# Decoder layer with self-attention, masked cross-attention and a routed expert layer

A Trainium2 kernel in raw Bass, and a series of changes to it. Each change is traced through the code, then its result is given.

The kernel runs self-attention, then masked cross-attention over 6656 padded keys, then a routed expert layer with layer norms, for 1024 queries and 16 heads taken in eight groups of two. For each group PE writes scores into the PSUM banks `SR`, DVE folds them into row maxima, and SP carries the negated, split maxima into rows of `Qs`. PE then computes score columns in `ST`, ACT takes `Exp` into `prob`, PE accumulates the values in `O`, and DVE copies and normalises the result through `osb` and `M`. The row-maximum work of the next group is interleaved with the columns of the current one. Every handover between engines is an explicit semaphore count, and cross-attention uses a pair count `n` that is read at run time from `steer`.

## The inputs

The reference program's inputs, by name, type and shape:

~~~text
x: float32 [1, 1024, 128]
ctx_1024: float32 [1, 6404, 128]
mask_SxS2_ik0: int32 [1024, 6404]
L0_attn_Wq: float32 [128, 128]
L0_attn_bq: float32 [128]
L0_attn_Wk: float32 [128, 8]
L0_attn_bk: float32 [8]
L0_attn_Wv: float32 [128, 8]
L0_attn_bv: float32 [8]
L0_attn_Wo: float32 [128, 128]
L0_attn_bo: float32 [128]
L0_xattn_Wq: float32 [128, 128]
L0_xattn_bq: float32 [128]
L0_xattn_Wk: float32 [128, 128]
L0_xattn_bk: float32 [128]
L0_xattn_Wv: float32 [128, 128]
L0_xattn_bv: float32 [128]
L0_xattn_Wo: float32 [128, 128]
L0_xattn_bo: float32 [128]
L0_ffn_router_w: float32 [8, 128]
L0_ffn_router_b: float32 [8]
L0_ffn_expert_w: float32 [8, 128, 128]
L0_ffn_expert_b: float32 [8, 128]
~~~

## The kernel

This version passes the check below. Parts that the changes do not touch are left out, as marked.

~~~python
from contextlib import ExitStack
from functools import partial
import concourse.bass as bass
from concourse import mybir
F32 = mybir.dt.float32
BF16 = mybir.dt.bfloat16
I32 = mybir.dt.int32
U8 = mybir.dt.uint8
ALU = mybir.AluOpType
ACT = mybir.ActivationFunctionType
AX = mybir.AxisListType
ds = bass.ds
P = 128
D = 128
Q = 1024
QT = Q // P
HEADS = 16
DH = D // HEADS
GH = 2
NG = HEADS // GH
KEYS = 6404
PAIR = 256
NP = -(-KEYS // PAIR)
KPAD = NP * PAIR
FRONT = KPAD - KEYS
NB = KPAD // P
SELF_PAIRS = Q // PAIR
MIN_PAIRS = 3
SPLIT = 3
SROWS = SPLIT * SPLIT * DH
PEN = SROWS
MAXROW = SROWS + 1
KR = MAXROW + SPLIT
CH = GH * PAIR // P
NBANK = GH * QT * PAIR // 512
E = 8
EPS = 1e-5
SCALE = float(DH) ** -0.5
PENALTY = -(2.0 ** 100)
VW = DH + 1
def decoder_layer(nc, t, out):
    ctx = ExitStack()
    with ctx:
        def sb(name, shape, dt=F32):
            return ctx.enter_context(nc.sbuf_tensor(name, shape, dt))
        def ps(name, shape):
            return ctx.enter_context(nc.psum_tensor(name, shape, F32))
        def sem(name):
            return ctx.enter_context(nc.semaphore(name))
        def dram(name, shape, dt):
            return nc.dram_tensor(name, shape, dt, kind="Internal").ap()
# ... lines 52 to 115 left out
        acc8 = Kx[:, 2, 0, KPAD // 2:KPAD].bitcast(U8)
        acc = Kx[:, 2, 1, :]
        we = Kx[:, 0, :, :].rearrange("p h k -> p (h k)")[:, 0:2 * E * D].bitcast(F32) \
            .rearrange("p (e o) -> p e o", e=E)
        qd = dram("qd", [SPLIT, D, Q], BF16)
        ksd = dram("ksd", [SPLIT * DH, Q], BF16)
        kd = dram("kd", [HEADS, SPLIT * DH, KPAD], BF16)
        tail = dram("tail", [1 + SPLIT, KPAD], BF16)
        ST = [ps(f"ST{n}", [P, Q]) for n in range(2)]
        SR = [ps(f"SR{n}", [P, 512]) for n in range(2)]
        O = ps("O", [P, 512])
        M = ps("M", [P, 512])
        sems = {n_: sem(n_) for n_ in (
            "in_x in_w cst0 cst q_out k_out k_in krow s_k_ready s_k_ev s_k_parts s_v_ready vs_ones vs_made "
            "mask_in0 mask_in1 mask_used mask_added mask_counts counted flags flag_sums steered pen_made "
            "ctx_in x_k_ready x_k_ev x_k_parts kd_out x_v_ready vf_made vx_made kx_in0 kx_in1 kx_in2 "
            "v_staged grow_in grow_ready grow_free gcol_in gcol_ready gcol_free dve_chain "
            "passed bo2 logits shifted router_exp coef coefT coefT_copied y_all y_bias f_res f_var f_std "
            "out_done stored").split()}
        for a_ in "sx":
            for n_ in ("q_ready q_parts q_in row_ready row_free mx mx_turned mx_copied mx_chain mx_parts "
                       "max_in0 max_in1 col_ready exp pv o_copied o_turned rden normed aT aT_copied y res "
                       "var std x xT xT_copied").split():
                sems[f"{a_}_{n_}"] = sem(f"{a_}_{n_}")
        def S(name):
            return sems[name]
        block = ctx.enter_context(nc.Block())
        def kstack(a, g, rows, hh, start, size):
            if a == "s":
                return Kself[0:rows, ds(start, size)]
            return Kx[0:rows, g % 3, hh, ds(start, size)]
        def loop(eng, start, end):
            if isinstance(end, int):
                yield from range(start, end)
            else:
                with eng.Fori(start, end) as i:
                    yield i
        def at(eng, value):
            return value if isinstance(value, int) else eng.snap(value)
        def wait_count(eng, semaphore, value):
            eng.wait_ge(semaphore, value)
            eng.sem_inc(S("passed"), 1)
        def pe_attention(pe, a, n, n1, general):
            rows_r = SROWS if a == "s" else SROWS + 1
            def row_bank(g, U, i, j):
                pe.wait_ge(S(a + "_row_free"), U * NBANK + (j + 1))
                hh = j // (NBANK // GH)
                for r in range(2):
                    qt = 2 * (j % (NBANK // GH)) + r
                    o = SR[j % 2][:, r * PAIR:(r + 1) * PAIR]
                    mm = nc.tensor.matmul(o, Qs[0:rows_r, GH * g + hh, qt * P:(qt + 1) * P],
                                          kstack(a, g, rows_r, hh, i * PAIR, PAIR),
                                          start=True, stop=not general, skip_group_check=True)
                    if general:
                        mm = nc.tensor.matmul(o, penI[:, :], grow[:, qt, :], start=False, stop=True,
                                              skip_group_check=True)
                mm.then_inc(S(a + "_row_ready"), 1)
            def row_begin(U):
                if general:
                    pe.wait_ge(S("grow_ready"), U + 1)
            def row_end():
                if general:
                    pe.drain().then_inc(S("grow_free"), 1)
            def column(g, T, i, c):
                b, hh = c // GH, c % GH
                pe.wait_ge(S(a + "_exp"), T * CH + (c + 1))
                if general and c == 0:
                    pe.wait_ge(S("gcol_ready"), T + 1)
                for half in range(2):
                    mm = nc.tensor.matmul(ST[c % 2][:, half * 512:(half + 1) * 512],
                                          kstack(a, g, KR, hh, i * PAIR + b * P, P),
                                          Qs[0:KR, GH * g + hh, half * 512:(half + 1) * 512],
                                          start=True, stop=not general, skip_group_check=True)
                    if general:
                        for qt in range(4 * half, 4 * half + 4):
                            mm = nc.tensor.matmul(ST[c % 2][:, qt * P:(qt + 1) * P],
                                                  gcol[:, qt, b * P:(b + 1) * P], penI[:, :],
                                                  start=False, stop=(qt % 4 == 3),
                                                  skip_group_check=True)
                mm.then_inc(S(a + "_col_ready"), 1)
                if general and c == CH - 1:
                    pe.drain().then_inc(S("gcol_free"), 1)
            def values(T, i, b, back=0):
                pe.wait_ge(S(a + "_exp"), T * CH + (GH * b + GH + 2 - CH * back))
                if a == "x":
                    pe.wait_ge(S("v_staged"), T * 2 + (b + 1 - 2 * back))
                for hh in range(GH):
                    for half in range(2):
                        r = 32 * (2 * hh + half)
                        v = Vs[:, 2 * i + b, :] if a == "s" else vst[:, b, hh, :]
                        mm = nc.tensor.matmul(O[r:r + VW, :], v,
                                              prob[:, GH * b + hh, half * 512:(half + 1) * 512],
                                              start=False, stop=False, skip_group_check=True)
                mm.then_inc(S(a + "_pv"), 1)
            def clear_o(g):
                if g:
                    pe.wait_ge(S(a + "_o_copied"), g)
                nc.tensor.matmul(O[:, :], zrow[:, 0:P], zrow[:, :], start=True, stop=False,
                                 skip_group_check=True)
            def max_turn(g):
                pe.wait_ge(S(a + "_mx"), n1 * (g + 1))
                if g >= 2:
                    pe.wait_ge(S(a + "_normed"), g - 1)
                nc.tensor.transpose(M[0:GH * QT, 0:P], mx[:, g % 2, :], ident[:, :]) \
                    .then_inc(S(a + "_mx_turned"), 1)
            def o_turn(g):
                pe.wait_ge(S(a + "_o_copied"), g + 1)
                pe.wait_ge(S(a + "_mx_copied"), min(g + 2, NG))
                for t_ in range(4):
                    mm = nc.tensor.transpose(M[:, t_ * P:(t_ + 1) * P], osb[:, t_ * P:(t_ + 1) * P],
                                             ident[:, :])
                mm.then_inc(S(a + "_o_turned"), 1)
            def loaded(g):
                if a == "x":
                    pe.wait_ge(S(f"kx_in{g % 3}"), n * (4 * 16 * (g // 3 + 1)))
            loaded(0)
            row_begin(0)
            for j in range(NBANK):
                row_bank(0, 0, 0, j)
            row_end()
            for i in loop(pe, 1, n):
                row_begin(i)
                for j in range(NBANK):
                    row_bank(0, i, i, j)
                row_end()
            loaded(1)
            row_begin(n)
            for j in range(NBANK):
                row_bank(1, n, 0, j)
                if j == 1:
                    max_turn(0)
            row_end()
            for g in range(NG):
                rows = g + 1 < NG
                T0 = at(pe, n * g)
                pe.wait_ge(S(f"{a}_max_in{g % 2}"), 16 * SPLIT * (g // 2 + 1))
                U0 = at(pe, T0 + n + 1)
                if rows:
                    row_begin(U0)
                column(g, T0, 0, 0)
                if rows:
                    row_bank(g + 1, U0, 1, 0), row_bank(g + 1, U0, 1, 1)
                column(g, T0, 0, 1)
                if rows:
                    row_bank(g + 1, U0, 1, 2), row_bank(g + 1, U0, 1, 3)
                column(g, T0, 0, 2)
                clear_o(g)
                if rows:
                    row_bank(g + 1, U0, 1, 4), row_bank(g + 1, U0, 1, 5)
                if g:
                    o_turn(g - 1)
                column(g, T0, 0, 3)
                if rows:
                    row_bank(g + 1, U0, 1, 6), row_bank(g + 1, U0, 1, 7)
                    row_end()
                values(T0, 0, 0)
                for i in loop(pe, 1, n1):
                    T = at(pe, T0 + i)
                    U = at(pe, T + n + 1)
                    if rows:
                        row_begin(U)
                    column(g, T, i, 0)
                    if rows:
                        row_bank(g + 1, U, i + 1, 0), row_bank(g + 1, U, i + 1, 1)
                    column(g, T, i, 1)
                    if rows:
                        row_bank(g + 1, U, i + 1, 2), row_bank(g + 1, U, i + 1, 3)
                    values(T, i - 1 if a == "s" else None, 1, back=1)
                    column(g, T, i, 2)
                    if rows:
                        row_bank(g + 1, U, i + 1, 4), row_bank(g + 1, U, i + 1, 5)
                    column(g, T, i, 3)
                    if rows:
                        row_bank(g + 1, U, i + 1, 6), row_bank(g + 1, U, i + 1, 7)
                        row_end()
                    values(T, i, 0)
                more = g + 2 < NG
                T = at(pe, T0 + n1)
                U = at(pe, T + n + 1)
                if more:
                    loaded(g + 2)
                    row_begin(U)
                column(g, T, n1, 0)
                if more:
                    row_bank(g + 2, U, 0, 0), row_bank(g + 2, U, 0, 1)
                column(g, T, n1, 1)
                if rows:
                    max_turn(g + 1)
                values(T, n1 - 1 if a == "s" else None, 1, back=1)
                column(g, T, n1, 2)
                if more:
                    row_bank(g + 2, U, 0, 2), row_bank(g + 2, U, 0, 3)
                column(g, T, n1, 3)
                if more:
                    row_bank(g + 2, U, 0, 4), row_bank(g + 2, U, 0, 5)
                values(T, n1, 0)
                if more:
                    row_bank(g + 2, U, 0, 6), row_bank(g + 2, U, 0, 7)
                    row_end()
                values(T, n1, 1)
            o_turn(NG - 1)
        def act_attention(act, a, n):
            with act.Fori(0, n * NG) as T:
                for c in range(CH):
                    act.wait_ge(S(a + "_col_ready"), T * CH + (c + 1))
                    if c % GH == 0:
                        act.wait_ge(S(a + "_pv"), T * 2 + (c // GH + 1))
                    nc.scalar.activation(prob[:, c, :], ST[c % 2][:, :], ACT.Exp).then_inc(S(a + "_exp"), 1)
        def dve_attention(dve, a, n, n1):
            parts = [0]
            def row_max(g, U, j, first):
                dve.wait_ge(S(a + "_row_ready"), U * NBANK + (j + 1))
                o = mx[:, g % 2, 2 * j:2 * j + 2] if first else mxt[:, 2 * j:2 * j + 2]
                nc.vector.tensor_reduce(o, SR[j % 2][:, :].rearrange("p (r k) -> p r k", r=2), AX.X,
                                        ALU.max).then_inc(S(a + "_row_free"), 1)
            def row_later(g, U, updates):
                for j in range(NBANK):
                    row_max(g, U, j, False)
                dve.wait_ge(S(a + "_row_free"), U * NBANK + (NBANK + 2))
                nc.vector.tensor_tensor(mx[:, g % 2, :], mx[:, g % 2, :], mxt[:, :], ALU.max) \
                    .then_inc(S(a + "_mx"), 1)
                (dve.wait_ge if a == "s" else partial(wait_count, dve))(S(a + "_mx"), updates)
            def split_max(g):
                def chain(ins):
                    parts[0] += 1
                    ins.then_inc(S(a + "_mx_chain"), 1)
                    dve.wait_ge(S(a + "_mx_chain"), parts[0])
                dve.wait_ge(S(a + "_mx_turned"), g + 1)
                if g:
                    dve.wait_ge(S(f"{a}_max_in{(g - 1) % 2}"), 16 * SPLIT * ((g - 1) // 2 + 1))
                nc.vector.tensor_scalar(negm[:, :], M[0:GH * QT, 0:P], -1.0, None, ALU.mult) \
                    .then_inc(S(a + "_mx_copied"), 1)
                dve.wait_ge(S(a + "_mx_copied"), g + 1)
                chain(nc.vector.tensor_copy(mxp[:, 0, :], negm[:, :]))
                chain(nc.vector.tensor_tensor(negr[:, :], negm[:, :], mxp[:, 0, :], ALU.subtract))
                chain(nc.vector.tensor_copy(mxp[:, 1, :], negr[:, :]))
                chain(nc.vector.tensor_tensor(negm[:, :], negr[:, :], mxp[:, 1, :], ALU.subtract))
                nc.vector.tensor_copy(mxp[:, 2, :], negm[:, :]).then_inc(S(a + "_mx_parts"), 1)
                dve.wait_ge(S(a + "_mx_parts"), g + 1)
            def copy_o(g):
                dve.wait_ge(S(a + "_pv"), n * (2 * (g + 1)) + 2)
                nc.vector.tensor_copy(osb[:, :], O[:, :]).then_inc(S(a + "_o_copied"), 1)
            def normalise(g):
                dve.wait_ge(S(a + "_o_turned"), g + 1)
                o = M[:, :].rearrange("p (t h f r) -> p t h f r", t=4, h=GH, f=2)
                nc.vector.reciprocal(rden[:, :, :], M[:, :].rearrange("p (t s r) -> p t s r", t=4, s=4)
                                     [:, :, :, DH]).then_inc(S(a + "_rden"), 1)
                dve.wait_ge(S(a + "_rden"), g + 1)
                rd = rden[:, :, :].rearrange("p t (h f) -> p t h f", h=GH)
                for hh in range(GH):
                    for half in range(2):
                        h0 = (GH * g + hh) * DH
                        ins = nc.vector.tensor_tensor(
                            attn[:, 4 * half:4 * half + 4, h0:h0 + DH], o[:, :, hh, half, 0:DH],
                            rd[:, :, hh, half].unsqueeze(2).to_broadcast([P, 4, DH]), ALU.mult)
                ins.then_inc(S(a + "_normed"), 1)
            dve.sem_inc(S(a + "_row_free"), 2)
            for j in range(NBANK):
                row_max(0, 0, j, True)
            for i in loop(dve, 1, n):
                row_later(0, i, i)
            for j in range(NBANK):
                row_max(1, n, j, True)
                if j == 1:
                    split_max(0)
            for g in range(NG):
                T0 = at(dve, n * g)
                done = at(dve, n1 * (g + 1))
                if g:
                    copy_o(g - 1)
                if g + 1 < NG:
                    row_later(g + 1, at(dve, T0 + n + 1), done + 1)
                if g:
                    normalise(g - 1)
                if g + 1 < NG:
                    for i in loop(dve, 1, n1):
                        row_later(g + 1, at(dve, T0 + n + 1 + i), done + 1 + i)
                    U = at(dve, T0 + n + n)
                    for j in range(NBANK):
                        if g + 2 < NG:
                            row_max(g + 2, U, j, True)
                        if j == 1:
                            split_max(g + 1)
            copy_o(NG - 1)
            normalise(NG - 1)
        def sp_max_rows(sp, a, g):
            sp.wait_ge(S(a + "_mx_parts"), g + 1)
            for k in range(SPLIT):
                sp.dma_start(Qs[MAXROW + k:MAXROW + k + 1, GH * g:GH * (g + 1), :]
                             .rearrange("o h (t f) -> o (h t) f", f=P),
                             mxp[:, k, :]).then_inc(S(f"{a}_max_in{g % 2}"), 16)
        def split3(e, src, rest, parts, chain):
            chain(e.tensor_copy(parts[0], src))
            chain(e.tensor_tensor(rest, src, parts[0], ALU.subtract))
            chain(e.tensor_copy(parts[1], rest))
            chain(e.tensor_tensor(src, rest, parts[1], ALU.subtract))
            chain(e.tensor_copy(parts[2], src))
        def chainer(eng, name):
            n_ = [0]
            def chain(ins):
                n_[0] += 1
                ins.then_inc(S(name), 1)
                eng.wait_ge(S(name), n_[0])
            return chain
        @block.sync
        def _(sp):
            def load(dst, src, name):
                sp.dma_start(dst, src).then_inc(S(name), 16)
# ... lines 424 to 441 left out
            load(down[:, :], t["countdown"].rearrange("(o f) -> o f", o=1).to_broadcast([P, NP]), "in_w")
            sp.wait_ge(S("cst"), 8)
            for h in range(2):
                load(Kself[PEN:PEN + 1, h * 512:(h + 1) * 512], zrow[0:1, :], "krow")
            for k in range(SPLIT):
                load(tail[1 + k, :].rearrange("(a b) -> a b", a=NB), ones[0:NB, :], "krow")
            def stack_q(a):
                base = {"s": 0, "x": 1}[a]
                for k in range(SPLIT):
                    sp.wait_ge(S(a + "_q_parts"), 2 * k + 1)
                    load(qd[k], qp[:, k, :], "q_out")
                sp.wait_ge(S("q_out"), 48 * (base + 1))
                for k in range(SPLIT):
                    for b in range(SPLIT):
                        r = (k * SPLIT + b) * DH
                        load(Qs[r:r + DH, :, :], qd[k].rearrange("(h d) q -> d h q", d=DH), a + "_q_in")
# ... lines 458 to 464 left out
            for g in range(NG):
                sp_max_rows(sp, "s", g)
            sp.wait_ge(S("steered"), 1)
            p0 = sp.snap(sp.value_load(steer[0:1, 0:1], min_val=0, max_val=NP - MIN_PAIRS))
            n = sp.snap(sp.value_load(steer[0:1, 1:2], min_val=MIN_PAIRS, max_val=NP))
            sp.wait_ge(S("pen_made"), 1)
            load(tail[0, :].rearrange("(a b) -> a b", a=NB), penr[:, :], "krow")
            with sp.Fori(0, n) as i:
                p = sp.snap(nc.s_assert_within(p0 + i, 0, NP - 1))
                wait_count(sp, S("x_v_ready"), i)
                sp.dma_start(ctxs[:, :], t["ctxT"][:, ds(p * PAIR, PAIR)]).then_inc(S("ctx_in"), 16)
                wait_count(sp, S("x_k_parts"), (i + 1) * 5)
                for b in range(SPLIT):
# ... lines 478 to 481 left out
            sp.wait_ge(S("krow"), 16 * (2 + SPLIT + 1))
            def load_k(g):
                if g >= 3:
                    wait_count(sp, S("x_pv"), n * (2 * (g - 2)) + 2)
                with sp.Fori(0, n) as i:
                    p = sp.snap(nc.s_assert_within(p0 + i, 0, NP - 1))
                    for k in range(SPLIT):
                        sp.dma_start(Kx[k * SPLIT * DH:(k + 1) * SPLIT * DH, g % 3, :, ds(i * PAIR, PAIR)],
                                     kd[GH * g:GH * (g + 1), :, ds(i * PAIR, PAIR)].rearrange("h r k -> r h k")) \
                            .then_inc(S(f"kx_in{g % 3}"), 16)
                    sp.dma_start(Kx[PEN:KR, g % 3, :, ds(i * PAIR, PAIR)],
                                 tail[:, ds(p * PAIR, PAIR)].rearrange("r (o k) -> r o k", o=1)
                                 .to_broadcast([1 + SPLIT, GH, PAIR])) \
                        .then_inc(S(f"kx_in{g % 3}"), 16)
            sp.wait_ge(S("counted"), 1)
            for g in range(3):
                load_k(g)
            for g in range(NG):
                sp_max_rows(sp, "x", g)
                if g >= 1 and g + 2 < NG:
                    load_k(g + 2)
            sp.wait_ge(S("x_normed"), NG)
            load(bo[:, :], t["bo_x"].rearrange("(o f) -> o f", o=1).to_broadcast([P, D]), "bo2")
            load(we, t["we"].rearrange("d (e o) -> d e o", e=E), "bo2")
            for q in range(QT):
                sp.wait_ge(S("out_done"), q + 1)
                load(out.rearrange("(t p) d -> p t d", p=P)[:, q, :], attn[:, q, :], "stored")
            sp.wait_ge(S("stored"), 16 * QT)
        @block.gpsimd
        def _(pool):
            g_ = nc.gpsimd
            g_.memset(ident[:, :], 0.0).then_inc(S("cst0"), 1)
            g_.memset(penI[:, :], 0.0).then_inc(S("cst0"), 1)
            g_.memset(real[:, :], 1.0).then_inc(S("cst0"), 1)
            pool.wait_ge(S("cst0"), 3)
            g_.affine_select(out=ident[:, :], in_=ident[:, :], compare_op=ALU.not_equal, fill=1.0, base=0,
                             pattern=[[-1, P]], channel_multiplier=1).then_inc(S("cst"), 1)
            g_.affine_select(out=penI[:, :], in_=penI[:, :], compare_op=ALU.not_equal, fill=PENALTY, base=0,
                             pattern=[[-1, P]], channel_multiplier=1).then_inc(S("cst"), 1)
            g_.affine_select(out=real[:, :], in_=real[:, :], compare_op=ALU.is_ge, fill=0.0, base=-FRONT,
                             pattern=[[P, NB]], channel_multiplier=1).then_inc(S("cst"), 1)
            g_.memset(ones[:, :], 1.0).then_inc(S("cst"), 1)
            g_.memset(zrow[:, :], 0.0).then_inc(S("cst"), 1)
            g_.memset(eps[:, :], EPS).then_inc(S("cst"), 1)
            pool.wait_ge(S("s_k_ev"), 1)
            ch = chainer(pool, "s_k_parts")
            split3(g_, kf8, kr8, [kp8[b] for b in range(SPLIT)], ch)
            half = KPAD // 4
            def load_mask(q):
                if q >= 2:
                    pool.wait_ge(S("mask_used"), 4 * (q - 1))
                pool.dma_start(maskI[q % 2], t["mask"][q * P:(q + 1) * P, :]).then_inc(S(f"mask_in{q % 2}"), 16)
            load_mask(0)
            load_mask(1)
            for q in range(QT):
                pool.wait_ge(S(f"mask_in{q % 2}"), 16 * (q // 2 + 1))
                dst = acc8 if q == 0 else dead8
                for c in range(4):
                    w = slice(c * half, (c + 1) * half)
                    g_.tensor_scalar(dst[:, w], maskI[q % 2][:, w], 0.0, None, ALU.is_equal) \
                        .then_inc(S("mask_used"), 1)
                pool.wait_ge(S("mask_used"), 4 * (q + 1))
                if q:
                    g_.tensor_tensor(acc8.bitcast(I32), acc8.bitcast(I32), dead8.bitcast(I32), ALU.add) \
                        .then_inc(S("mask_added"), 1)
                    pool.wait_ge(S("mask_added"), q)
                if q + 2 < QT:
                    load_mask(q + 2)
# ... lines 550 to 559 left out
                def ch(ins):
                    k[0] += 1
                    ins.then_inc(S("x_k_parts"), 1)
                    wait_count(pool, S("x_k_parts"), c5 + k[0])
                split3(g_, kf[:, :], kr[:, :], [kp[:, b, :] for b in range(SPLIT)], ch)
            def stage_v(g, T, i, b):
                wait_count(pool, S("x_pv"), T * 2 + (b + 1))
                g_.tensor_copy(vst[:, b, :, :], Vx[:, ds(i * 2 + b, 1), GH * g:GH * (g + 1), :]
                               .rearrange("p o h d -> p (o h) d")).then_inc(S("v_staged"), 1)
            def gen_fetch(dst, view, U, i):
                wait_count(pool, S(view + "_free"), U + 1)
                pool.dma_start(gint[:, :, :], t["mask"].rearrange("(t p) k -> p t k", p=P)
                               [:, :, ds(i * PAIR, PAIR)]).then_inc(S(view + "_in"), 16)
                wait_count(pool, S(view + "_in"), U * 16 + 16)
                g_.tensor_scalar(dst[:, :, :], gint[:, :, :], 0.0, None, ALU.is_equal) \
                    .then_inc(S(view + "_ready"), 1)
                wait_count(pool, S(view + "_ready"), U + 1)
# ... lines 577 to 583 left out
                def step(g, T, i, gr, ir):
                    if gen:
                        gen_fetch(gcol, "gcol", T, i)
                        if gr < NG:
                            gen_fetch(grow, "grow", pool.snap(T + n + 1), ir)
                    stage_v(g, T, i, 0)
                    stage_v(g, T, i, 1)
# ... lines 591 to 600 left out
        def layer_norm(dve, a, chain):
            for q in range(QT):
                dve.wait_ge(S(a + "_res"), q + 1)
                chain(nc.vector.bn_stats(stat[:, q, :], x[:, q, :]))
                nc.vector.bn_aggr(mv[:, q, :], stat[:, q, :]).then_inc(S(a + "_var"), 1)
            dve.wait_ge(S(a + "_std"), 1)
            chain(nc.vector.reciprocal(rstd[:, :], rstd[:, :]))
        @block.vector
        def _(dve):
# ... lines 610 to 614 left out
            def scaled_q(a, bq):
                dve.wait_ge(S(a + "_q_ready"), 1)
                dve.wait_ge(S("in_x" if a == "s" else "in_w"), 16 * (7 if a == "s" else 14))
                ch(v.tensor_scalar(qf, ST[0][:, :], bq[:, 0:1], SCALE, ALU.add, ALU.mult))
                n_ = [0]
                def c2(ins):
                    n_[0] += 1
                    ins.then_inc(S(a + "_q_parts"), 1)
                    dve.wait_ge(S(a + "_q_parts"), n_[0])
                split3(v, qf, qr, [qp[:, b, :] for b in range(SPLIT)], c2)
# ... lines 625 to 633 left out
            def project_out(a):
# ... lines 635 to 637 left out
                if a == "x":
                    dve.wait_ge(S("bo2"), 32)
                for q in range(QT):
                    dve.wait_ge(S(a + "_y"), q // 4 + 1)
# ... lines 642 to 648 left out
                v.tensor_copy(xT[:, :], ST[0][:, :]).then_inc(S(a + "_xT_copied"), 1)
            dve.wait_ge(S("counted"), 1)
            ch(v.tensor_copy(cnt[:, :], M[:, 0:NB]))
            ch(v.tensor_scalar(lp[:, 0:NB], cnt[:, :], float(Q), None, ALU.is_lt))
            v.scalar_tensor_tensor(out=lp[:, NB:2 * NB], in0=cnt[:, :], scalar=0.0, in1=lp[:, 0:NB],
                                   op0=ALU.is_gt, op1=ALU.mult).then_inc(S("flags"), 1)
            dve.wait_ge(S("flag_sums"), 1)
            ch(v.tensor_reduce(sm[:, 0, :], M[:, 64:64 + NB].rearrange("p (k b) -> p k b", b=2), AX.X, ALU.max))
            ch(v.tensor_reduce(sc1[:, 1:2], M[:, 64 + NB:64 + 2 * NB], AX.X, ALU.max))
# ... lines 658 to 663 left out
            ch(v.tensor_tensor(sc1[:, 5:6], sc1[:, 3:4], sc1[:, 4:5], ALU.max))
            ch(v.tensor_scalar(sc1[:, 6:7], sc1[:, 5:6], float(NP), None, ALU.mult))
            ch(v.tensor_tensor(sc1[:, 6:7], sc1[:, 6:7], sc1[:, 2:3], ALU.max))
            ch(v.tensor_scalar(sc1[:, 6:7], sc1[:, 6:7], float(MIN_PAIRS), None, ALU.max))
            ch(v.tensor_scalar(sc1[:, 7:8], sc1[:, 6:7], -1.0, float(NP), ALU.mult, ALU.add))
            ch(v.tensor_copy(steer[0:1, 0:1], sc1[0:1, 7:8]))
            ch(v.tensor_copy(steer[0:1, 1:2], sc1[0:1, 6:7]))
            ch(v.tensor_scalar(steer[0:1, 3:4], sc1[0:1, 6:7], -1.0, None, ALU.add))
            v.tensor_copy(steer[0:1, 2:3], sc1[0:1, 5:6]).then_inc(S("steered"), 1)
            ch(v.tensor_scalar(sc1[:, 0:1], sc1[:, 5:6], -PENALTY, PENALTY, ALU.mult, ALU.add))
            v.tensor_scalar(penr[:, :], M[0:NB, 192:192 + P], float(Q), sc1[0:NB, 0:1], ALU.is_equal,
                            ALU.mult).then_inc(S("pen_made"), 1)
            dve.wait_ge(S("pen_made"), 1)
            n = dve.snap(dve.value_load(steer[0:1, 1:2], min_val=MIN_PAIRS, max_val=NP))
            n1 = dve.snap(dve.value_load(steer[0:1, 3:4], min_val=MIN_PAIRS - 1, max_val=NP - 1))
            p0 = dve.snap(dve.value_load(steer[0:1, 0:1], min_val=0, max_val=NP - MIN_PAIRS))
            with dve.Fori(0, n) as i:
                dve.wait_ge(S("x_k_ready"), i + 1)
                dve.wait_ge(S("x_k_parts"), i * 5)
                v.tensor_scalar(kf[:, :], ST[0][:, 0:PAIR], bk_x[:, 0:1], None, ALU.add).then_inc(S("x_k_ev"), 1)
                dve.wait_ge(S("x_v_ready"), i + 1)
                for b in range(2):
# ... lines 686 to 690 left out
                    v.tensor_scalar(dst[:, :, 0:DH], vf[:, b, :].rearrange("p (h d) -> p h d", d=DH),
                                    real[:, ds(blk, 1)], None, ALU.mult).then_inc(S("vx_made"), 1)
                    v.tensor_copy(dst[:, :, DH:DH + 1], real[:, ds(blk, 1)].unsqueeze(1)
                                  .to_broadcast([P, HEADS, 1])).then_inc(S("vx_made"), 1)
# ... lines 695 to 698 left out
            project_out("x")
            dve.wait_ge(S("logits"), 1)
            L = M[:, 0:QT * E].rearrange("p (t e) -> p t e", e=E)
            def bc(a):
                return a.unsqueeze(2).to_broadcast([P, QT, E])
            ch(v.tensor_tensor(lg[:, 0], L, br[:, :].unsqueeze(1).to_broadcast([P, QT, E]), ALU.add))
            ch(v.tensor_reduce(rsm[:, 0, :], lg[:, 0], AX.X, ALU.max))
            ch(v.tensor_tensor(lg[:, 1], lg[:, 0], bc(rsm[:, 0, :]), ALU.subtract))
            v.tensor_tensor(lg[:, 3], lg[:, 0], bc(rsm[:, 0, :]), ALU.is_equal).then_inc(S("shifted"), 1)
            dve.wait_ge(S("shifted"), 1)
            ch(v.tensor_tensor(lg[:, 3], lg[:, 3], down[:, NP - E:NP].unsqueeze(1).to_broadcast([P, QT, E]), ALU.mult))
            ch(v.tensor_reduce(rsm[:, 1, :], lg[:, 3], AX.X, ALU.max))
            ch(v.tensor_tensor(lg[:, 4], lg[:, 3], bc(rsm[:, 1, :]), ALU.is_equal))
            dve.wait_ge(S("router_exp"), 1)
            ch(v.tensor_reduce(rsm[:, 2, :], lg[:, 2], AX.X, ALU.add))
            ch(v.reciprocal(rsm[:, 3, :], rsm[:, 2, :]))
            v.tensor_tensor(lg[:, 5], lg[:, 4], bc(rsm[:, 3, :]), ALU.mult).then_inc(S("coef"), 1)
            dve.wait_ge(S("coef"), 1)
            for q in range(QT):
                dve.wait_ge(S("coefT"), q + 1)
                v.tensor_copy(coefT[:, :], M[0:E, 128:128 + P]).then_inc(S("coefT_copied"), 1)
                dve.wait_ge(S("y_all"), q + 1)
                dve.wait_ge(S("y_bias"), q + 1)
                ch(v.tensor_tensor(x[:, q, :], x[:, q, :], M[:, 256:256 + D], ALU.add))
                for e in range(E):
# ... lines 724 to 726 left out
                    if e + 1 < E:
                        ch(ins)
                ins.then_inc(S("f_res"), 1)
            layer_norm(dve, "f", ch)
            for q in range(QT):
                v.tensor_scalar(attn[:, q, :], x[:, q, :], mv[:, q, 0:1], rstd[:, q:q + 1],
                                ALU.subtract, ALU.mult).then_inc(S("out_done"), 1)
        @block.scalar
        def _(act):
            def std(a):
                act.wait_ge(S(a + "_var"), QT)
                act.wait_ge(S("cst"), 8)
                nc.scalar.activation(rstd[:, :], mv[:, :, 1], ACT.Sqrt, bias=eps[:, 0:1]).then_inc(S(a + "_std"), 1)
            act.sem_inc(S("s_exp"), 2)
            act_attention(act, "s", SELF_PAIRS)
            std("s")
            act.wait_ge(S("steered"), 1)
            n = act.snap(act.value_load(steer[0:1, 1:2], min_val=MIN_PAIRS, max_val=NP))
            act.sem_inc(S("x_exp"), 2)
            act_attention(act, "x", n)
            std("x")
            act.wait_ge(S("shifted"), 1)
            nc.scalar.activation(lg[:, 2], lg[:, 1], ACT.Exp).then_inc(S("router_exp"), 1)
            std("f")
        @block.tensor
        def _(pe):
            mmul = nc.tensor.matmul
            pe.wait_ge(S("in_x"), 16 * 7)
# ... lines 755 to 758 left out
            def project_q(a, w):
                for h in range(2):
                    mm = mmul(ST[0][:, h * 512:(h + 1) * 512], w[:, :], xT[:, h * 512:(h + 1) * 512],
                              start=True, stop=True)
                mm.then_inc(S(a + "_q_ready"), 1)
# ... lines 764 to 766 left out
            mm.then_inc(S("s_v_ready"), 1)
            pe.wait_ge(S("cst"), 8)
            pe.wait_ge(S("in_w"), 16 * 14)
            pe.wait_ge(S("vs_made"), 1)
# ... lines 771 to 774 left out
            pe.wait_ge(S("s_q_parts"), 5)
            pe.sem_inc(S("s_pv"), 2)
            pe_attention(pe, "s", SELF_PAIRS, SELF_PAIRS - 1, False)
            pe.wait_ge(S("s_normed"), NG)
            pe.wait_ge(S("mask_counts"), 1)
            for j in range(NB):
                mm = mmul(M[:, j:j + 1], acc[:, j * P:(j + 1) * P], ones[:, 0:1], start=True, stop=True)
            mm.then_inc(S("counted"), 1)
            pe.wait_ge(S("flags"), 1)
            mmul(M[:, 64:64 + 2 * NB], ones[:, :], lp[:, :], start=True, stop=True)
            nc.tensor.transpose(M[0:NB, 192:192 + P], cnt[:, :], ident[:, :]).then_inc(S("flag_sums"), 1)
            pe.wait_ge(S("steered"), 1)
            n = pe.snap(pe.value_load(steer[0:1, 1:2], min_val=MIN_PAIRS, max_val=NP))
            n1 = pe.snap(pe.value_load(steer[0:1, 3:4], min_val=MIN_PAIRS - 1, max_val=NP - 1))
            general = pe.snap(pe.value_load(steer[0:1, 2:3], min_val=0, max_val=1))
            with pe.Fori(0, n) as i:
                pe.wait_ge(S("ctx_in"), i * 16 + 16)
                pe.wait_ge(S("vx_made"), i * 4)
                mmul(ST[0][:, 0:PAIR], wk_x[:, :], ctxs[:, :], start=True, stop=True).then_inc(S("x_k_ready"), 1)
                for b in range(2):
                    mm = mmul(ST[1][:, b * D:(b + 1) * D], ctxs[:, b * P:(b + 1) * P], wv_x[:, :],
                              start=True, stop=True)
                mm.then_inc(S("x_v_ready"), 1)
            def project_out(a, w):
                pe.wait_ge(S(a + "_normed"), NG)
                if a == "s":
                    pe.wait_ge(S("vx_made"), n * 4)
# ... lines 802 to 824 left out
            for q in range(QT):
                mm = mmul(M[:, q * E:(q + 1) * E], xT[:, q * P:(q + 1) * P], wr[:, :], start=True, stop=True)
            mm.then_inc(S("logits"), 1)
            pe.wait_ge(S("bo2"), 32)
            for q in range(QT):
                if q >= 2:
                    pe.wait_ge(S("f_res"), q - 1)
                for h in range(2):
                    mm = mmul(ST[q % 2][:, h * 512:(h + 1) * 512], xT[:, q * P:(q + 1) * P],
# ... lines 834 to 841 left out
def kernel(**inputs):
# ... lines 843 to 861 left out
    for name, v in laid.items():
        v = np.ascontiguousarray(v)
        arrays["in_" + name] = v
        t[name] = nc.dram_tensor("in_" + name, v.shape, mybir.dt.from_np(v.dtype), kind="ExternalInput").ap()
    out = nc.dram_tensor("out_0", (Q, D), F32, kind="ExternalOutput").ap()
# ... lines 867 to 870 left out
~~~

## The check

Each version is built for the chip and then run in the instruction-level simulator with its race detector on. The run must end, and the outputs must be finite and agree with the reference within bounds. A version can fail by a data race (a PSUM bank conflict among them), a semaphore race, a deadlock, NaN or inf, wrong values, a read of memory that it has not written, or a refusal by the build. The simulator fills memory that was never written with NaN and refuses most reads of bytes that still belong to an earlier tile.

## Change 1, to the kernel above

~~~diff
--- before.py
+++ after.py
@@ -498,8 +498,8 @@
                 load_k(g)
             for g in range(NG):
                 sp_max_rows(sp, "x", g)
-                if g >= 1 and g + 2 < NG:
-                    load_k(g + 2)
+                if g >= 2 and g + 1 < NG:
+                    load_k(g + 1)
             sp.wait_ge(S("x_normed"), NG)
             load(bo[:, :], t["bo_x"].rearrange("(o f) -> o f", o=1).to_broadcast([P, D]), "bo2")
             load(we, t["we"].rearrange("d (e o) -> d e o", e=E), "bo2")
~~~

The change makes the sync engine issue the cross-attention `load_k` calls for groups 3 and up one iteration later, after `sp_max_rows` of the group just before. Two things are to be checked: whether `load_k(g + 1)` is reached without any PE work that comes after `loaded(g + 1)`, and whether `Kx[:, g % 3]` is overwritten only after the last matmul that reads its earlier group.

`loaded(3)` on PE waits for `kx_in0` to reach `n * (4 * 16 * (g // 3 + 1))`, that is 128n. `load_k(0)` gives n trips of four DMAs at 16, so 64n; the rest must come from `load_k(3)`, since `load_k(6)`, the other call that raises `kx_in0`, is issued later still. SP now issues that at `g = 2`, after `sp_max_rows(sp, "x", 2)`, which waits for `x_mx_parts` to reach 3, the end of `split_max(2)`. DVE calls `split_max(2)` in its pass `g = 1`, at `j == 1`, behind `row_max(3, U, 0, True)`. With U = 3n that waits for `x_row_ready` 24n + 1, which `row_bank(3, U, 0, 0)` raises, and PE issues it behind `loaded(3)`.

The slot itself is safe. `load_k(3)` waits for `x_pv` at 2n + 2, the count `copy_o(0)` uses for the finished group 0, and `column(0, T, n1, 3)`, the last reader of that slot, precedes the final `values` on PE.

The circle is closed: PE waits at `loaded(3)` for SP, SP in `sp_max_rows` for DVE, and DVE in `row_max` for PE.

Verdict: it deadlocks.

Result: the version deadlocked.

~~~text
DeadlockException: Deadlock detected!
simulate(): machine quiescent with 6 timeline(s) still parked — deadlock:
  Core 0: PE waits for SP, SP waits for DVE, DVE waits for PE.
  The program has branches, so an instruction said to be still to come may never run.
  Core 0: PE is stuck at I-13914 (FusedRegOps, just before kernel.py:185): kx_in0 (Sem132) is 320 and must be >= 640. SP I-400 (DMACopy, kernel.py:489) would add 16, but comes 10 instructions after I-371, where SP is stuck; 7 more instructions would add to it.
  Core 0: SP is stuck at I-371 (DMACopy, kernel.py:404): x_mx_parts (Sem195) is 2 and must be >= 3. DVE I-3951 (TensorCopy, kernel.py:353) would add 1, but comes 9 instructions after I-3934, where DVE is stuck; 5 more instructions would add to it.
[cut]
~~~

## Change 2, to the kernel above

This one passes the check and is taken as given; a later change starts from it.

~~~diff
--- before.py
+++ after.py
@@ -334,7 +334,7 @@
                 dve.wait_ge(S(a + "_row_free"), U * NBANK + (NBANK + 2))
                 nc.vector.tensor_tensor(mx[:, g % 2, :], mx[:, g % 2, :], mxt[:, :], ALU.max) \
                     .then_inc(S(a + "_mx"), 1)
-                (dve.wait_ge if a == "s" else partial(wait_count, dve))(S(a + "_mx"), updates)
+                dve.wait_ge(S(a + "_mx"), updates)
             def split_max(g):
                 def chain(ins):
                     parts[0] += 1
~~~

## Change 3, on top of change 2

~~~diff
--- before.py
+++ after.py
@@ -1,5 +1,4 @@
 from contextlib import ExitStack
-from functools import partial
 import concourse.bass as bass
 from concourse import mybir
 F32 = mybir.dt.float32
@@ -127,10 +126,10 @@
         M = ps("M", [P, 512])
         sems = {n_: sem(n_) for n_ in (
             "in_x in_w cst0 cst q_out k_out k_in krow s_k_ready s_k_ev s_k_parts s_v_ready vs_ones vs_made "
-            "mask_in0 mask_in1 mask_used mask_added mask_counts counted flags flag_sums steered pen_made "
+            "mask_in0 mask_in1 mask_used mask_added mask_counts counted flags flag_sums cntT steered pen_made "
             "ctx_in x_k_ready x_k_ev x_k_parts kd_out x_v_ready vf_made vx_made kx_in0 kx_in1 kx_in2 "
             "v_staged grow_in grow_ready grow_free gcol_in gcol_ready gcol_free dve_chain "
-            "passed bo2 logits shifted router_exp coef coefT coefT_copied y_all y_bias f_res f_var f_std "
+            "bo2 logits shifted router_exp coef coefT coefT_copied y_all y_bias f_res f_var f_std "
             "out_done stored").split()}
         for a_ in "sx":
             for n_ in ("q_ready q_parts q_in row_ready row_free mx mx_turned mx_copied mx_chain mx_parts "
@@ -154,7 +153,7 @@
             return value if isinstance(value, int) else eng.snap(value)
         def wait_count(eng, semaphore, value):
             eng.wait_ge(semaphore, value)
-            eng.sem_inc(S("passed"), 1)
+            eng.wait_ge(S("cst"), 1)
         def pe_attention(pe, a, n, n1, general):
             rows_r = SROWS if a == "s" else SROWS + 1
             def row_bank(g, U, i, j):
@@ -498,8 +497,8 @@
                 load_k(g)
             for g in range(NG):
                 sp_max_rows(sp, "x", g)
-                if g >= 1 and g + 2 < NG:
-                    load_k(g + 2)
+                if g >= 2 and g + 1 < NG:
+                    load_k(g + 1)
             sp.wait_ge(S("x_normed"), NG)
             load(bo[:, :], t["bo_x"].rearrange("(o f) -> o f", o=1).to_broadcast([P, D]), "bo2")
             load(we, t["we"].rearrange("d (e o) -> d e o", e=E), "bo2")
@@ -670,6 +669,7 @@
             ch(v.tensor_copy(steer[0:1, 1:2], sc1[0:1, 6:7]))
             ch(v.tensor_scalar(steer[0:1, 3:4], sc1[0:1, 6:7], -1.0, None, ALU.add))
             v.tensor_copy(steer[0:1, 2:3], sc1[0:1, 5:6]).then_inc(S("steered"), 1)
+            dve.wait_ge(S("cntT"), 1)
             ch(v.tensor_scalar(sc1[:, 0:1], sc1[:, 5:6], -PENALTY, PENALTY, ALU.mult, ALU.add))
             v.tensor_scalar(penr[:, :], M[0:NB, 192:192 + P], float(Q), sc1[0:NB, 0:1], ALU.is_equal,
                             ALU.mult).then_inc(S("pen_made"), 1)
@@ -781,8 +781,8 @@
                 mm = mmul(M[:, j:j + 1], acc[:, j * P:(j + 1) * P], ones[:, 0:1], start=True, stop=True)
             mm.then_inc(S("counted"), 1)
             pe.wait_ge(S("flags"), 1)
-            mmul(M[:, 64:64 + 2 * NB], ones[:, :], lp[:, :], start=True, stop=True)
-            nc.tensor.transpose(M[0:NB, 192:192 + P], cnt[:, :], ident[:, :]).then_inc(S("flag_sums"), 1)
+            mmul(M[:, 64:64 + 2 * NB], ones[:, :], lp[:, :], start=True, stop=True).then_inc(S("flag_sums"), 1)
+            nc.tensor.transpose(M[0:NB, 192:192 + P], cnt[:, :], ident[:, :]).then_inc(S("cntT"), 1)
             pe.wait_ge(S("steered"), 1)
             n = pe.snap(pe.value_load(steer[0:1, 1:2], min_val=MIN_PAIRS, max_val=NP))
             n1 = pe.snap(pe.value_load(steer[0:1, 3:4], min_val=MIN_PAIRS - 1, max_val=NP - 1))
~~~

The change replaces `passed` with a wait on `cst` in `wait_count`, issues later `load_k` calls after the next group's `sp_max_rows`, and signals the `cnt` transpose through `cntT`. Two things are to be checked: whether `load_k(g + 1)` is reached without PE work that follows `loaded(g + 1)`, and whether every DVE read of `M` is ordered against the matmul and transpose writing it.

`load_k(3)` now follows `sp_max_rows(sp, "x", 2)`, which needs `x_mx_parts` at 3 from `split_max(2)`. DVE reaches that behind `row_max(3, U, 0, True)`, whose scores PE writes only after `loaded(3)`, and `loaded(3)` waits for `load_k(3)`. That is a closed circle, but it lies in cross-attention, which PE enters only after `steered`; the flag work on `M` comes earlier.

`M` is `[P, 512]` in fp32, 2048 bytes per partition, one bank. The matmul into `M[:, 64:64 + 2 * NB]` now raises `flag_sums` itself, and the transpose into `M[0:NB, 192:192 + P]` follows, raising only `cntT`. DVE waits for `flag_sums` and issues the `tensor_reduce` of `M[:, 64:64 + NB]` over 128 partitions. Its wait on `cntT` stands later, before `penr`. Nothing orders the transpose, on partitions 0 to 51, against that read.

The columns differ, but the Trainium skill, "PSUM — Partial Sum Buffer", counts a collision by bank and 32-partition quadrant, without arbitration, so the read can return wrong data.

Verdict: it fails with a data race.

Result: the version failed with a data race.

~~~text
PsumBankConflict: PSUM bank conflict (core 0): DVE READ(M) and the earlier PE WRITE(M) both use PSUM bank 7, partitions 0-31, and nothing orders them: the earlier instruction is PE instruction #1138 and engine DVE is only synchronized with PE instructions through #1137. Two engines may not access one 2048-byte PSUM bank within the same 32-partition quadrant at the same time, reads included and whether or not their bytes overlap (here partitions 0-51 on PE and 0-127 on DVE): the bank is one single-ported RAM per partition and the hardware does not arbitrate. On trn2 the NEFF runs to completion and NRT reports TRAINIUM_NC_ERROR_TYPE_PSUM_COLLISION (NRT_EXEC_COMPLETED_WITH_ERR, code 1004), a colliding read can return corrupted data and a colliding Activation or DVE write is mostly dropped; measured for every pairing of a PE write, an Activation read or write and a DVE read or write in one block, clean across quadrants and across banks. Order the two with a semaphore wait, or put them on different banks. (neuron-cc's scheduler fences such pairs, in a pass concourse does not run; Tile serializes the accesses to each PSUM bank.)
[cut]
~~~

## Change 4, to the kernel above

~~~diff
--- before.py
+++ after.py
@@ -214,6 +214,8 @@
                                  skip_group_check=True)
             def max_turn(g):
                 pe.wait_ge(S(a + "_mx"), n1 * (g + 1))
+                if g:
+                    pe.wait_ge(S(a + "_mx_copied"), g)
                 if g >= 2:
                     pe.wait_ge(S(a + "_normed"), g - 1)
                 nc.tensor.transpose(M[0:GH * QT, 0:P], mx[:, g % 2, :], ident[:, :]) \
@@ -221,6 +223,8 @@
             def o_turn(g):
                 pe.wait_ge(S(a + "_o_copied"), g + 1)
                 pe.wait_ge(S(a + "_mx_copied"), min(g + 2, NG))
+                if g:
+                    pe.wait_ge(S(a + "_normed"), g)
                 for t_ in range(4):
                     mm = nc.tensor.transpose(M[:, t_ * P:(t_ + 1) * P], osb[:, t_ * P:(t_ + 1) * P],
                                              ident[:, :])
~~~

The change adds PE waits: `max_turn(g)` also waits for `_mx_copied` to reach `g`, and `o_turn(g)` for `_normed` to reach `g`. Two things are to be checked: whether DVE finishes `normalise(g - 1)` without PE work that follows `o_turn(g)`, and whether DVE reaches the `_mx_copied` increment of `split_max(g - 1)` without PE work that follows `max_turn(g)`.

`normalise(g - 1)` raises `_normed` to g and runs in DVE's pass g. Before it stand `copy_o(g - 1)` and, while g + 1 < NG, the first `row_later(g + 1, ...)`; it then needs `_o_turned` at g. The eight row banks for that `row_later` and `o_turn(g - 1)` are all issued in PE's pass g, while `o_turn(g)` comes in pass g + 1, or after the loop for g = 7. The wait asks for nothing behind itself. `o_turn(g)` already waited for `_o_copied` at g + 1, which `copy_o(g)` raises after `normalise(g - 1)` in the DVE stream.

`split_max(g - 1)` raises `_mx_copied` to g, once per call, and needs `_mx_turned` at g from `max_turn(g - 1)`. PE issues `max_turn(g)` late in its pass g - 1. That pass opened with a wait on `_max_in{(g - 1) % 2}`, raised by SP's DMAs for group g - 1, and SP starts those after `_mx_parts` reaches g, the last step of `split_max(g - 1)`. The count g is therefore already there when `max_turn(g)` asks, so neither added wait can close a circle.

Verdict: it passes the check.

Result: the version passed the check.
